# A change to a kernel

A Trainium2 kernel in raw Bass. Each change is traced through the code before it is run; then its result is given, and at the end why.

## The inputs

The reference program's inputs, by name, type and shape:

~~~text
x: float32 [32, 32, 128]
ctx_1024: float32 [32, 257, 128]
mask_BxSxS2_ik0: int32 [32, 32, 257]
mask_Bx1x1xS2_ik0: int32 [32, 1, 1, 257]
L0_xattn_Wq: float32 [128, 128]
L0_xattn_bq: float32 [128]
L0_xattn_Wk: float32 [128, 128]
L0_xattn_bk: float32 [128]
L0_xattn_Wv: float32 [128, 128]
L0_xattn_bv: float32 [128]
L0_xattn_Wo: float32 [128, 128]
L0_xattn_bo: float32 [128]
L0_attn_w_qkv: float32 [128, 384]
L0_attn_b_qkv: float32 [384]
L0_attn_w_proj: float32 [128, 128]
L0_attn_b_proj: float32 [128]
L0_ffn_ln_g: float32 [128]
L0_ffn_ln_b: float32 [128]
L0_ffn_abel_w: float32 [128, 128]
L0_ffn_abel_b: float32 [128]
L0_ffn_gate_w_moe: float32 [128, 8]
L0_ffn_gate_b_moe: float32 [8]
L0_ffn_w1: float32 [8, 128, 512]
L0_ffn_b1: float32 [8, 512]
L0_ffn_w2: float32 [8, 512, 128]
L0_ffn_b2: float32 [8, 128]
L0_ffn_gens: float32 [3, 128, 128]
L0_ffn_mix_w: float32 [256, 1]
L0_ffn_mix_b: float32 [1]
L1_xattn_Wq: float32 [128, 128]
L1_xattn_bq: float32 [128]
L1_xattn_Wk: float32 [128, 128]
L1_xattn_bk: float32 [128]
L1_xattn_Wv: float32 [128, 128]
L1_xattn_bv: float32 [128]
L1_xattn_Wo: float32 [128, 128]
L1_xattn_bo: float32 [128]
L1_attn_qK: float32 [128, 128]
L1_attn_qV: float32 [128, 128]
L1_attn_kK: float32 [128, 128]
L1_attn_kV: float32 [128, 128]
L1_attn_vK: float32 [128, 128]
L1_attn_vV: float32 [128, 128]
L1_attn_pK: float32 [128, 128]
L1_attn_pV: float32 [128, 128]
L1_attn_fK: float32 [512, 128]
L1_attn_fV: float32 [512, 128]
L1_ffn_router_w: float32 [8, 128]
L1_ffn_router_b: float32 [8]
L1_ffn_W: float32 [8, 128, 256]
L1_ffn_V: float32 [8, 128, 256]
L1_ffn_W_out: float32 [8, 256, 128]
~~~

## The kernel

This version passes the check below. Parts that the changes do not touch are left out, as marked.

~~~python
import concourse.bass as bass
from concourse import mybir
from contextlib import ExitStack
NB, NQ, NK, D = 32, 32, 257, 128
TOKENS = NB * NQ
P = 128
TILES = TOKENS // P
BPT = P // NQ
GROUPS = 2
TPG = TILES // GROUPS
GW = TPG * P
H, HD = 16, D // 16
HG = 4
HPG = H // HG
KC = NK // P
LAST = KC * P
NE, DF, DH = 8, 4 * D, 256
CAPACITY = 2 * 512 * 2 // NE
EPS = 1e-5
NEG = -1e30
SQUARINGS, ORDER = 3, 10
def perceiver(nc, io, out_d, stop_after=None):
    fp32, i32, u32 = mybir.dt.float32, mybir.dt.int32, mybir.dt.uint32
    ALU, ACT, AX = mybir.AluOpType, mybir.ActivationFunctionType, mybir.AxisListType.X
    ctx = ExitStack()
    with ctx:
        def sb(name, shape, dt=fp32):
            return ctx.enter_context(nc.sbuf_tensor(name, shape, dt))
# ... lines 29 to 45 left out
        def stage_of(name):
            stage, _, rest = name.partition("_")
            return (stage, rest) if rest in in_stages and stage in in_stages[rest] else (None, name)
        def sem(name):
            name = stage_of(name)[1]
            if name not in sems:
                sems[name] = ctx.enter_context(nc.semaphore(name))
            return sems[name]
        def nth(name, n):
            stage, rest = stage_of(name)
            if stage is not None:
                stages = list(in_stages[rest])
                n = n + sum(in_stages[rest][st] for st in stages[:stages.index(stage)])
            return sem(name), n
        x = sb("x", [P, TILES, D])
        res = sb("res", [P, TILES, D])
        h = sb("h", [P, TILES, D])
        hT = sb("hT", [P, TOKENS])
        qT = sb("qT", [P, TOKENS])
        kT = sb("kT", [P, TOKENS])
        oT = sb("oT", [P, TOKENS])
        aT = sb("aT", [P, TOKENS])
        r1 = sb("r1", [P, NB * KC * D])
        ctxT = sb("ctxT", [P, NB, NK])
        r3 = sb("r3", [P, 4096])
        r4 = sb("r4", [P, 4096])
        r5 = sb("r5", [P, 4096])
        r6 = sb("r6", [P, 4096])
        ctx_last = sb("ctx_last", [NB, D])
        ident = sb("ident", [P, P])
        ones = sb("ones", [P, P])
        blk = sb("blk", [P, HG, HPG])
        head_mask = sb("head_mask", [P, HPG])
        v_mask = sb("v_mask", [P, HG, HPG, HD])
# ... lines 80 to 94 left out
        cols = sb("cols", [P, 16])
# ... lines 96 to 134 left out
        w_e = sb("w_e", [P, 4, D])
        bo1_row = sb("bo1_row", [P, D])
        e_group16 = sb("e_group16", [4 * HG, BPT, HG])
        e_group = sb("e_group", [4 * HG, HG])
        e_last_in = sb("e_last_in", [P, 2, BPT * HG])
        e_v_last = sb("e_v_last", [BPT * HG, 2, D])
        e_p_last = sb("e_p_last", [P, BPT, BPT * HG])
        e_p_lastT = sb("e_p_lastT", [BPT * HG, 2, P])
# ... lines 143 to 145 left out
        e_inv = sb("e_inv", [P, BPT * HG])
# ... lines 147 to 152 left out
        bank = [ctx.enter_context(nc.psum_tensor(f"bank{i}", [P, 512], fp32)) for i in range(8)]
        ctx_keys = r1[:, :].rearrange("p (b c d) -> p b c d", b=NB, c=KC)
        BQ0, BV0, BQ, BK, BV, BK0, LN_G, LN_B, BQ1, BK1, BV1 = range(11)
        def group_bank(g, k):
            return bank[4 * g + k]
        def gx(t, g):
            return t[:, g * TPG:(g + 1) * TPG, :] if len(t.shape) == 3 else t[:, g * GW:(g + 1) * GW]
        step_count = {"v": 0, "g": 0, "a": 0}
        def link(eng, key, ins):
            step_count[key] += 1
            ins.then_inc(sem("step_" + key), 1)
            eng.wait_ge(sem("step_" + key), step_count[key])
        def k_heads(g):
            return (r4 if g == 0 else r5)[:, 0:TPG * 512].rearrange("p (j b n) -> p j b n", j=TPG, b=BPT)
        def v_heads(g):
            return (r4 if g == 0 else r5)[:, TPG * 512:2 * TPG * 512].rearrange("p (j b n) -> p j b n", j=TPG, b=BPT)
        def probs(g):
            return r3[:, g * 2048:(g + 1) * 2048].rearrange("p (a j n) -> p a j n", a=HG, j=TPG)
        def v_in(g):
            return r3[:, g * 2048:(g + 1) * 2048].rearrange("p (j b n) -> p j b n", j=TPG, b=BPT)
        def probsT(g):
            return r6[:, g * 2048:(g + 1) * 2048].rearrange("p (j a n) -> p j a n", j=TPG, a=HG)
        def b_probs(t):
            return r3[:, t * NK:(t + 1) * NK]
        def b_probsT(t):
            return r5[:, t * LAST:(t + 1) * LAST]
# ... lines 179 to 181 left out
        def in_slots(t, at, n):
            return [t[:, at + i * n:at + (i + 1) * n] for i in range(2)]
        e_k = [a.rearrange("p (b k) -> p b k", b=BPT) for a in in_slots(r1, 0, BPT * NK)]
        e_keep = [a.rearrange("p (b k) -> p b k", b=BPT) for a in in_slots(r1, 2 * BPT * NK, BPT * NK)]
        e_add = [a.rearrange("p (b k) -> p b k", b=BPT) for a in
                 (r1[:, 4 * BPT * NK:5 * BPT * NK], r6[:, 0:BPT * NK])]
        e_mask = [a.bitcast(i32).rearrange("p (b k) -> p b k", b=BPT) for a in in_slots(r6, BPT * NK, BPT * NK)]
        e_q = [a.rearrange("p (b h q) -> p b h q", b=BPT, h=HPG) for a in in_slots(res[:, :, :].rearrange("p t d -> p (t d)"), 0, 512)]
        e_probs = [(r3[:, b * HG * NK:(b + 1) * HG * NK] if b < 3 else r4[:, 0:HG * NK]).rearrange("p (g k) -> p g k", g=HG)
                   for b in range(BPT)]
        e_ctx = [a.rearrange("p (b k) -> p b k", b=BPT) for a in in_slots(r4, NK * HG, BPT * LAST)]
        e_v = [a.rearrange("p (b c d) -> p b c d", b=BPT, c=KC) for a in in_slots(r5, 0, BPT * LAST)]
        e_probsT = [a.rearrange("p (c g n) -> p c g n", c=KC, g=HG) for a in in_slots(r5, 2 * BPT * LAST, KC * 512)]
        e_inv_tok = aT[:, :].rearrange("p (s b n) -> p s b n", s=2, b=BPT)
        e_scale = h[:, 0:TPG, :].rearrange("p b (g q) -> p b g q", g=HPG)
        e_out = h[:, TPG:TILES, :].rearrange("p b (g q) -> p b g q", g=HPG)
# ... lines 198 to 203 left out
        before = r1[:, G0:G0 + P]
# ... lines 205 to 207 left out
        def patterns(g):
            return r3[:, g * 2048:g * 2048 + 1536].rearrange("p (j i n) -> p j i n", j=TPG, i=3)
        def p_probs(g):
            return r3[:, g * 2048:g * 2048 + 512].rearrange("p (j n) -> p j n", j=TPG)
        def f_probs(g):
            return (r4 if g == 0 else r5)[:, 0:2048].rearrange("p (j c n) -> p j c n", j=TPG, c=4)
        def silu_b(n):
            return r5[:, n * 512:(n + 1) * 512]
# ... lines 216 to 219 left out
        def hidden(slot):
            return (r3 if slot == 0 else r4)[:, :].rearrange("p (c n) -> p c n", c=4)
        block = ctx.enter_context(nc.Block())
        def w1_d(e):
            return io["L0_ffn_w1"].rearrange("e p f -> (e p) f")[bass.ds(e * D, D), :]
        def w2_d(e):
            return io["L0_ffn_w2"].rearrange("e f d -> (e f) d")[bass.ds(e * DF, DF), :].rearrange("(c p) d -> p c d", c=4)
        @block.sync
        def _(sp):
# ... lines 229 to 273 left out
            def load_expert(e, slot):
                sp.dma_start(w1[:, slot, :], w1_d(e)).then_inc(sem(f"d_w1_loaded{slot}"), 16)
                sp.dma_start(w2[:, slot, :, :], w2_d(e)).then_inc(sem(f"d_w2_loaded{slot}"), 16)
# ... lines 277 to 285 left out
            def load_mask(t, slot):
                src = io["mask_Bx1x1xS2_ik0"].rearrange("b a c k -> (a c) (b k)")[:, bass.ds(t * BPT * NK, BPT * NK)]
                sp.dma_start(r6[:, (1 + slot) * BPT * NK:(2 + slot) * BPT * NK].bitcast(i32),
                             src.broadcast_to([P, BPT * NK])).then_inc(sem(f"e_mask_loaded{slot}"), 16)
            sp.wait_ge(sem("d_done"), 1)
            load_mask(0, 0)
            load_mask(1, 1)
            with sp.Fori(1, TILES // 2) as pair_of_tiles:
                for slot in range(2):
                    t = 2 * pair_of_tiles + slot
                    sp.wait_ge(sem("e_prep"), t - 1)
                    load_mask(t, slot)
            def load_gated(e, slot):
                for i, name in enumerate(("W", "V")):
                    sp.dma_start(w1[:, slot, i * DH:(i + 1) * DH],
                                 io["L1_ffn_" + name].rearrange("e p f -> (e p) f")[bass.ds(e * D, D), :]).then_inc(sem(f"g_w1_loaded{slot}"), 16)
            def load_gated_out(e, slot):
                sp.dma_start(w2[:, slot, 0:2, :], io["L1_ffn_W_out"].rearrange("e f d -> (e f) d")[bass.ds(e * DH, DH), :]
                             .rearrange("(c p) d -> p c d", c=2)).then_inc(sem(f"g_w2_loaded{slot}"), 16)
# ... lines 305 to 318 left out
        def pool_rstd(gp, ph, g, n):
            gp.wait_ge(*nth(ph + "_var", g + 1))
            sl = slice(g * TPG, (g + 1) * TPG)
            mh = minus_half[:, 0:n * TPG].rearrange("p (n t) -> p n t", n=n)
            nc.gpsimd.tensor_tensor(rstd[:, 0:n, sl], var_eps[:, 0:n, sl], mh, ALU.pow).then_inc(sem(ph + "_rstd"), 1)
        def pool_add_row(gp, ph, g, row, loaded):
            gp.wait_ge(*nth(loaded[0], loaded[1]))
            gp.wait_ge(*nth(ph + "_h", g + 1))
            nc.gpsimd.tensor_tensor(gx(x, g), gx(x, g), row[:, :].unsqueeze(1).broadcast_to([P, TPG, D]), ALU.add).then_inc(sem(ph + "_x_bias"), 1)
# ... lines 328 to 346 left out
        def pool_inv_tok(gp, ph, g):
            gp.wait_ge(*nth(ph + "_inv", g + 1))
            for j in range(TPG):
                dst = h[:, g * TPG + j, :].rearrange("p (a h d) -> p a h d", a=HG, h=HPG)
                i = nc.gpsimd.tensor_copy(dst, head_inv[:, g, :, j * HPG:(j + 1) * HPG].unsqueeze(3).broadcast_to([P, HG, HPG, HD]))
            i.then_inc(sem(ph + "_inv_tok"), 1)
        @block.gpsimd
        def _(gp):
# ... lines 355 to 363 left out
            def keep(t, pattern, base, chan, fill, op=ALU.is_ge):
                link(gp, "g", nc.gpsimd.affine_select(out=t, in_=t, compare_op=op, fill=fill, base=base,
                                                      pattern=pattern, channel_multiplier=chan))
# ... lines 367 to 377 left out
            gp.sem_inc(sem("constants"), 1)
# ... lines 379 to 406 left out
            with gp.Fori(0, TILES // 2) as pair_of_tiles:
                for slot in range(2):
                    t = 2 * pair_of_tiles + slot
                    gp.wait_ge(sem("e_done"), t + 1)
                    gp.wait_ge(sem(f"e_mask_loaded{slot}"), 16 * (pair_of_tiles + 1))
                    nc.gpsimd.tensor_tensor(e_q[slot],
                                            qT[:, bass.ds(t * P, P)].rearrange("p (b q) -> p b q", b=BPT).unsqueeze(2).broadcast_to([P, BPT, HPG, NQ]),
                                            head_mask[:, :].unsqueeze(1).unsqueeze(3).broadcast_to([P, BPT, HPG, NQ]),
                                            ALU.mult)
                    nc.gpsimd.tensor_scalar(e_keep[slot], e_mask[slot], 0, 0.0, ALU.is_equal, ALU.is_equal)
                    nc.gpsimd.tensor_scalar(e_add[slot], e_mask[slot], 0, -10000.0 * HD ** 0.5, ALU.is_equal, ALU.mult)
                    nc.gpsimd.tensor_copy(e_ctx[slot], ctxT[:, bass.ds(BPT * t, BPT), 0:LAST])
                    nc.gpsimd.tensor_copy(e_last_in[:, slot, :].rearrange("p (b g) -> p b g", b=BPT),
                                          ctxT[:, bass.ds(BPT * t, BPT), LAST:NK].broadcast_to([P, BPT, HG])).then_inc(sem("e_prep"), 1)
                    for b in range(BPT):
                        gp.wait_ge(*nth("e_exp", BPT * t + (b + 1)))
                        nc.gpsimd.tensor_tensor(e_p_last[:, b, b * HG:(b + 1) * HG], e_probs[b][:, :, LAST:NK].rearrange("p g a -> p (g a)"),
                                                ones[:, 0:HG], ALU.mult).then_inc(sem("e_p_last"), 1)
                        gp.wait_ge(*nth("e_inv", BPT * t + (b + 1)))
                        nc.gpsimd.tensor_tensor(e_inv_tok[:, slot, b, :].rearrange("p (g f) -> p g f", g=HG),
                                                e_inv[:, b * HG:(b + 1) * HG].unsqueeze(2).broadcast_to([P, HG, NQ]),
                                                ones[:, :].rearrange("p (g f) -> p g f", g=HG), ALU.mult).then_inc(sem("e_inv_tok"), 1)
# ... lines 429 to 443 left out
        def dve_layer_norm(v, ph, g, src, twice=False):
            t0 = g * TPG
            for j in range(t0, t0 + TPG):
                i = nc.vector.bn_stats(stats[:, j, :], src[:, j, :])
            link(v, "v", i)
            for j in range(t0, t0 + TPG):
                i = nc.vector.bn_aggr(mean_var[:, j, :], stats[:, j, :])
            link(v, "v", i)
            var = mean_var[:, t0:t0 + TPG, 1:2].rearrange("p t a -> p (t a)")
            i = nc.vector.tensor_scalar(var_eps[:, 0, t0:t0 + TPG], var, EPS, None, ALU.add)
            if twice:
                i = nc.vector.tensor_scalar(var_eps[:, 1, t0:t0 + TPG], var, 1.0 + EPS, EPS * EPS, ALU.mult, ALU.add)
            i.then_inc(sem(ph + "_var"), 1)
        def dve_normalise(v, ph, g, src, twice=False):
            t0 = g * TPG
            v.wait_ge(*nth(ph + "_rstd", g + 1))
            for n, dst in (((0, res), (1, h)) if twice else ((0, h),)):
                for j in range(t0, t0 + TPG):
                    i = nc.vector.tensor_scalar(dst[:, j, :], src[:, j, :], mean_var[:, j, 0:1], rstd[:, n, j:j + 1],
                                                ALU.subtract, ALU.mult)
            i.then_inc(sem(ph + "_h"), 1)
        def pe_transpose_group(pe, g, src, k, ready):
            for s, n in ready:
                pe.wait_ge(*nth(s, n))
            for j in range(TPG):
                i = nc.tensor.transpose(group_bank(g, k)[:, j * P:(j + 1) * P], src[:, g * TPG + j, :], ident[:, :])
            return i
# ... lines 471 to 589 left out
        def _(pe):
            pe.wait_ge(sem("constants"), 1)
# ... lines 592 to 736 left out
            def up(e, slot, first):
                pe.wait_ge(*nth(f"d_w1_loaded{slot}", 8 * (e - slot) + 16))
                for n in range(8):
                    if not (first and n < 4):
                        pe.wait_ge(sem("d_gelu"), 8 * e + (n - 3))
                    c, g = n // GROUPS, n % GROUPS
                    nc.tensor.matmul(bank[n % 4][:, :], w1[:, slot, c * P:(c + 1) * P], gx(hT, g), start=True, stop=True).then_inc(sem("d_up"), 1)
# ... lines 744 to 775 left out
            for g in range(GROUPS):
                pe.wait_ge(*nth("e_hT", g + 1))
                nc.tensor.matmul(group_bank(g, 1)[:, :], w_e[:, 0, :], gx(hT, g), start=True, stop=True).then_inc(sem("e_q_p"), 1)
            pe.wait_ge(*nth("e_qT", GROUPS))
            def keys_values(t, slot):
                for b in range(BPT):
                    nc.tensor.matmul(bank[b][:, 0:NK], w_e[:, 1, :], ctxT[:, bass.ds(BPT * t + b, 1), :].rearrange("p a k -> p (a k)"),
                                     start=True, stop=True).then_inc(sem("e_k_p"), 1)
                pe.wait_ge(sem("e_prep"), t + 1)
                for b in range(BPT):
                    for c in range(KC):
                        i = nc.tensor.matmul(bank[5 + b // 2][:, ((b % 2) * KC + c) * D:((b % 2) * KC + c + 1) * D],
                                             e_ctx[slot][:, b, c * P:(c + 1) * P], w_e[:, 2, :], start=True, stop=True)
                    if b % 2:
                        i.then_inc(sem("e_v_p"), 1)
                pe.wait_ge(sem("e_done"), t + 2)
                nc.tensor.matmul(bank[4][0:BPT * HG, 0:D], e_last_in[:, slot, :], w_e[:, 2, :], start=True, stop=True).then_inc(sem("e_v_last_p"), 1)
            def scores(t, slot, b):
                if b == 0:
                    pe.wait_ge(sem("e_k"), BPT * t + BPT)
                else:
                    pe.wait_ge(sem("e_masked"), BPT * t + b)
                for g in range(HG):
                    i = nc.tensor.matmul(bank[g][:, 0:NK], e_q[slot][g * NQ:(g + 1) * NQ, b, :, :].rearrange("p h q -> p (h q)"),
                                         e_k[slot][g * NQ:(g + 1) * NQ, b, :], start=True, stop=True, tile_position=(g * NQ, 0))
                i.then_inc(sem("e_scores"), 1)
            def transpose_probs(t, slot, b):
                pe.wait_ge(*nth("e_exp", BPT * t + (b + 1)))
                if b == 0:
                    pe.wait_ge(*nth("e_v", 2 * t + 2))
                    pe.wait_ge(sem("e_v_last"), t + 1)
                else:
                    pe.wait_ge(sem("e_pT_a"), BPT * t + b)
                    pe.wait_ge(sem("e_pT_v"), BPT * t + b)
                for c in range(KC):
                    for g in range(HG):
                        i = nc.tensor.transpose(bank[5 + c][:, g * P:(g + 1) * P], e_probs[b][:, g, c * P:(c + 1) * P], ident[:, :])
                    i.then_inc(sem(f"e_pT{c}"), 1)
                pe.wait_ge(sem("e_p_last"), BPT * t + (b + 1))
                nc.tensor.transpose(bank[4][0:BPT * HG, P:2 * P], e_p_last[:, b, :], ident[:, :]).then_inc(sem("e_p_last_p"), 1)
            def outputs(t, slot, b):
                pe.wait_ge(sem("e_p_lastT"), BPT * t + (b + 1))
                pe.wait_ge(sem("e_pT_a"), BPT * t + (b + 1))
                pe.wait_ge(sem("e_pT_v"), BPT * t + (b + 1))
                nc.tensor.matmul(bank[7][:, b * P:(b + 1) * P], e_v_last[:, slot, :], e_p_lastT[:, b % 2, :], start=True, stop=False)
                for c in range(KC):
                    for g in range(HG):
                        i = nc.tensor.matmul(bank[7][g * NQ:(g + 1) * NQ, b * P:(b + 1) * P], e_v[slot][:, b, c, g * NQ:(g + 1) * NQ],
                                             e_probsT[b % 2][:, c, g, :], start=False, stop=c == KC - 1, tile_position=(0, g * NQ))
                i.then_inc(sem("e_out"), 1)
            with pe.Fori(0, TILES // 2) as pair_of_tiles:
                for slot in range(2):
                    t = 2 * pair_of_tiles + slot
                    keys_values(t, slot)
                    scores(t, slot, 0)
                    for b in range(1, BPT):
                        scores(t, slot, b)
                        transpose_probs(t, slot, b - 1)
                        outputs(t, slot, b - 1)
                    transpose_probs(t, slot, BPT - 1)
                    outputs(t, slot, BPT - 1)
                    pe.wait_ge(*nth("e_inv_tok", BPT * t + BPT))
                    for b in range(BPT):
                        i = nc.tensor.transpose(bank[4][:, b * P:(b + 1) * P], e_inv_tok[:, slot, b, :], ident[:, :])
                    i.then_inc(sem("e_inv_p"), 1)
# ... lines 841 to 960 left out
        def _(a_):
            def out_of_bank(dst, src, wait, done, bias=None, scale=None):
                a_.wait_ge(*nth(wait[0], wait[1]))
                if bias is None and scale is None:
                    i = nc.scalar.activation(dst, src, ACT.Copy)
                else:
                    i = nc.scalar.activation(dst, src, ACT.Identity, bias=bias if bias is not None else 0.0,
                                             scale=scale if scale is not None else 1.0)
                i.then_inc(sem(done), 1)
# ... lines 970 to 1040 left out
            def exps(t, slot, b):
                a_.wait_ge(sem("e_masked"), BPT * t + (b + 1))
                for g in range(HG):
                    n = b * HG + g
                    i = nc.scalar.activation(e_probs[b][:, g, :], e_probs[b][:, g, :], ACT.Exp, bias=e_nmax[:, n:n + 1], scale=HD ** -0.5,
                                             accum_out=e_sum[:, n:n + 1])
                i.then_inc(sem("e_exp"), 1)
            def probs_out(t, slot, b):
                a_.wait_ge(sem("e_pT0"), BPT * t + (b + 1))
                nc.scalar.activation(e_probsT[b % 2][:, 0, :, :], bank[5][:, :].rearrange("p (g n) -> p g n", g=HG), ACT.Copy).then_inc(sem("e_pT_a"), 1)
            with a_.Fori(0, TILES // 2) as pair_of_tiles:
                for slot in range(2):
                    t = 2 * pair_of_tiles + slot
                    for k in range(2):
                        a_.wait_ge(sem("e_v_p"), 2 * t + (k + 1))
                        nc.scalar.activation(e_v[slot][:, 2 * k:2 * k + 2, :, :], bank[5 + k][:, :].rearrange("p (b c d) -> p b c d", b=2, c=KC),
                                             ACT.Copy).then_inc(sem("e_v"), 1)
                    exps(t, slot, 0)
                    for b in range(1, BPT):
                        exps(t, slot, b)
                        probs_out(t, slot, b - 1)
                    probs_out(t, slot, BPT - 1)
            for g in range(GROUPS):
                a_.wait_ge(sem("e_done"), 2 + TPG * (g + 1))
                nc.scalar.activation(gx(oT, g), gx(oT, g), ACT.Identity, bias=cols[:, BV1:BV1 + 1]).then_inc(sem("e_obT"), 1)
            out_of_bank(w_bT[:, 0:3, :], bank[2][:, 0:3 * P].rearrange("p (i n) -> p i n", i=3), ("f_wT_p", 1), "f_wT")
            out_of_bank(f_kT, bank[3][:, :], ("f_wT_p", 2), "f_wT")
# ... lines 1068 to 1114 left out
        def _(v):
# ... lines 1116 to 1120 left out
            v.wait_ge(sem("constants"), 1)
# ... lines 1122 to 1225 left out
            v.sem_inc(sem("d_done"), 1)
            v.sem_inc(sem("e_done"), 2)
# ... lines 1228 to 1231 left out
            def masked(t, slot, b):
                v.wait_ge(sem("constants"), 1)
                v.wait_ge(*nth("e_scores", BPT * t + (b + 1)))
                for g in range(HG):
                    n = b * HG + g
                    i = nc.vector.tensor_tensor_reduce(out=e_probs[b][:, g, :], in0=bank[g][:, 0:NK], in1=e_add[slot][:, b, :], scale=1.0,
                                                       scalar=-3e38, op0=ALU.add, op1=ALU.max, accum_out=e_max[:, n:n + 1])
                i.then_inc(sem("e_max"), 1)
                v.wait_ge(sem("e_max"), BPT * t + (b + 1))
                nc.vector.tensor_scalar(e_nmax[:, b * HG:(b + 1) * HG], e_max[:, b * HG:(b + 1) * HG], -HD ** -0.5, None, ALU.mult).then_inc(sem("e_masked"), 1)
            def probs_in(t, slot, b):
                v.wait_ge(*nth("e_exp", BPT * t + (b + 1)))
                nc.vector.reciprocal(e_inv[:, b * HG:(b + 1) * HG], e_sum[:, b * HG:(b + 1) * HG]).then_inc(sem("e_inv"), 1)
                v.wait_ge(sem("e_pT1"), BPT * t + (b + 1))
                nc.vector.tensor_copy(e_probsT[b % 2][:, 1, :, :], bank[6][:, :].rearrange("p (g n) -> p g n", g=HG)).then_inc(sem("e_pT_v"), 1)
                v.wait_ge(sem("e_p_last_p"), BPT * t + (b + 1))
                nc.vector.tensor_copy(e_p_lastT[:, b % 2, :], bank[4][0:BPT * HG, P:2 * P]).then_inc(sem("e_p_lastT"), 1)
            with v.Fori(0, TILES // 2) as pair_of_tiles:
                for slot in range(2):
                    t = 2 * pair_of_tiles + slot
                    v.wait_ge(sem("e_prep"), t + 1)
                    for b in range(BPT):
                        v.wait_ge(*nth("e_k_p", BPT * t + (b + 1)))
                        nc.vector.scalar_tensor_tensor(e_k[slot][:, b, :], bank[b][:, 0:NK], cols[:, BK1:BK1 + 1], e_keep[slot][:, b, :],
                                                       ALU.add, ALU.mult).then_inc(sem("e_k"), 1)
                    v.wait_ge(sem("e_v_last_p"), t + 1)
                    nc.vector.tensor_tensor(e_v_last[:, slot, :].rearrange("p (g f) -> p g f", g=HG), bank[4][0:BPT * HG, 0:D].rearrange("p (g f) -> p g f", g=HG),
                                            e_group[:, :].unsqueeze(2).broadcast_to([BPT * HG, HG, NQ]), ALU.mult).then_inc(sem("e_v_last"), 1)
                    masked(t, slot, 0)
                    for b in range(1, BPT):
                        masked(t, slot, b)
                        probs_in(t, slot, b - 1)
                    probs_in(t, slot, BPT - 1)
                    v.wait_ge(sem("e_inv_p"), t + 1)
                    head = head_mask[:, :].unsqueeze(1).unsqueeze(3).broadcast_to([P, BPT, HPG, NQ])
                    nc.vector.tensor_tensor(e_scale, bank[4][:, :].rearrange("p (b h q) -> p b h q", b=BPT, h=HPG), head, ALU.mult).then_inc(sem("e_scale"), 1)
                    v.wait_ge(sem("e_scale"), t + 1)
                    nc.vector.tensor_tensor(e_out, bank[7][:, :].rearrange("p (b h q) -> p b h q", b=BPT, h=HPG), e_scale, ALU.mult).then_inc(sem("e_scaled"), 1)
                    v.wait_ge(sem("e_scaled"), t + 1)
                    nc.vector.tensor_reduce(oT[:, bass.ds(t * P, P)].rearrange("p (b q) -> p b q", b=BPT), e_out.rearrange("p b h q -> p b q h"),
                                            AX, ALU.add).then_inc(sem("e_done"), 1)
# ... lines 1273 to 1281 left out
            def negative_max(ph, kinds, tiles, scores_of, done):
                k0, k1 = kinds
                for t in tiles:
                    i = nc.vector.tensor_reduce(f_max[:, k0:k1, t:t + 1], scores_of(t), AX, ALU.max)
                link(v, "v", i)
                a, b = tiles[0], tiles[-1] + 1
                nc.vector.tensor_scalar(f_nmax[:, k0:k1, a:b], f_max[:, k0:k1, a:b], -D ** -0.5, None, ALU.mult).then_inc(sem(done), 1)
# ... lines 1289 to 1349 left out
            def gated_hidden(e, slot):
                for n in range(4):
                    c, g = n // GROUPS, n % GROUPS
                    v.wait_ge(sem("g_silu"), 4 * e + (n + 1))
                    nc.vector.tensor_tensor(hidden(slot)[:, c, g * GW:(g + 1) * GW], bank[2 * (n % 2)][:, :], silu_b(n), ALU.mult).then_inc(sem("g_hidden"), 1)
# ... lines 1355 to 1377 left out
_OUT = ((32, 32, 128), "float32")
def kernel(**inputs):
# ... lines 1380 to 1385 left out
    for name, value in inputs.items():
        a = _np.ascontiguousarray(value)
        arrays[f"in_{name}"] = a
        io[name] = nc.dram_tensor(f"in_{name}", a.shape, _mybir.dt.from_np(a.dtype), kind="ExternalInput").ap()
    out = nc.dram_tensor("out_0", _OUT[0], _mybir.dt.from_np(_np.dtype(_OUT[1])), kind="ExternalOutput").ap()
# ... lines 1391 to 1394 left out
~~~

## The check

Each version is built for the chip and then run in the instruction-level simulator with its race detector on. The run must end, and the outputs must be finite and agree with the reference within bounds. A version can fail by a data race, a semaphore race, a deadlock, NaN or inf, wrong values, a read of memory that it has not written, or a refusal by the build. The simulator fills memory that was never written with NaN and refuses most reads of bytes that still belong to an earlier tile. The race detector takes semaphore waits and drains, with what follows from them, as order. Queue order serves between TensorE's matmuls and transposes, except in the row-tile case below; on another engine it does not order a compute instruction's write after an earlier compute instruction's read, whatever the distance. It also counts as data races, when nothing orders them, two engines on one PSUM bank and 32-partition quadrant, reads included; two matmuls from different row tiles of one tiling mode into one bank and quadrant; and two Pool instructions in which different Q7 cores both read or both write the same 16 partitions, the cores being counted from each operand's start partition. A wait on an engine's compute instruction covers its earlier compute instructions. Most reads of SBUF or PSUM bytes last written under another tensor's name are refused, padding included.

## Change 1, to the kernel above

~~~diff
--- before.py
+++ after.py
@@ -157,6 +157,20 @@
             return bank[4 * g + k]
         def gx(t, g):
             return t[:, g * TPG:(g + 1) * TPG, :] if len(t.shape) == 3 else t[:, g * GW:(g + 1) * GW]
+        def first_batches(t):
+            return isinstance(t, int) and t == 0
+        def later(step, t, slot, b, n):
+            t, slot = (t, slot) if b + n < BPT else (t + 1, 1 - slot)
+            if not (isinstance(t, int) and t == TILES):
+                step(t, slot, (b + n) % BPT)
+        def over_batches(eng, step):
+            with eng.Fori(0, TILES // 2 - 1) as pair_of_tiles:
+                for slot in range(2):
+                    for b in range(BPT):
+                        step(2 * pair_of_tiles + slot, slot, b)
+            for slot in range(2):
+                for b in range(BPT):
+                    step(TILES - 2 + slot, slot, b)
         step_count = {"v": 0, "g": 0, "a": 0}
         def link(eng, key, ins):
             step_count[key] += 1
@@ -179,22 +193,18 @@
         b_last = r6[:, 0:TILES * NB].rearrange("p (t b) -> p t b", t=TILES)
         b_lastT = r6[0:NB, 512:512 + TILES * P].rearrange("p (t n) -> p t n", t=TILES)
         b_mask = r4[:, 0:TILES * NK].rearrange("p (t k) -> p t k", t=TILES)
-        def in_slots(t, at, n):
-            return [t[:, at + i * n:at + (i + 1) * n] for i in range(2)]
-        e_k = [a.rearrange("p (b k) -> p b k", b=BPT) for a in in_slots(r1, 0, BPT * NK)]
-        e_keep = [a.rearrange("p (b k) -> p b k", b=BPT) for a in in_slots(r1, 2 * BPT * NK, BPT * NK)]
-        e_add = [a.rearrange("p (b k) -> p b k", b=BPT) for a in
-                 (r1[:, 4 * BPT * NK:5 * BPT * NK], r6[:, 0:BPT * NK])]
-        e_mask = [a.bitcast(i32).rearrange("p (b k) -> p b k", b=BPT) for a in in_slots(r6, BPT * NK, BPT * NK)]
-        e_q = [a.rearrange("p (b h q) -> p b h q", b=BPT, h=HPG) for a in in_slots(res[:, :, :].rearrange("p t d -> p (t d)"), 0, 512)]
+        def ring(t, at, n):
+            return t[:, at:at + BPT * n].rearrange("p (b n) -> p b n", b=BPT)
+        e_k, e_keep, e_add = (ring(r1, i * BPT * NK, NK) for i in range(3))
+        e_q = ring(r1, 3 * BPT * NK, HG * P)
+        e_mask = [r6[:, i * BPT * NK:(i + 1) * BPT * NK].bitcast(i32).rearrange("p (b k) -> p b k", b=BPT) for i in range(2)]
+        e_ctx = ring(r6, 2 * BPT * NK, LAST)
         e_probs = [(r3[:, b * HG * NK:(b + 1) * HG * NK] if b < 3 else r4[:, 0:HG * NK]).rearrange("p (g k) -> p g k", g=HG)
                    for b in range(BPT)]
-        e_ctx = [a.rearrange("p (b k) -> p b k", b=BPT) for a in in_slots(r4, NK * HG, BPT * LAST)]
-        e_v = [a.rearrange("p (b c d) -> p b c d", b=BPT, c=KC) for a in in_slots(r5, 0, BPT * LAST)]
-        e_probsT = [a.rearrange("p (c g n) -> p c g n", c=KC, g=HG) for a in in_slots(r5, 2 * BPT * LAST, KC * 512)]
-        e_inv_tok = aT[:, :].rearrange("p (s b n) -> p s b n", s=2, b=BPT)
-        e_scale = h[:, 0:TPG, :].rearrange("p b (g q) -> p b g q", g=HPG)
-        e_out = h[:, TPG:TILES, :].rearrange("p b (g q) -> p b g q", g=HPG)
+        e_v = ring(r5, 0, LAST).rearrange("p b (c d) -> p b c d", c=KC)
+        e_probsT = [r5[:, (i + 1) * KC * 512:(i + 2) * KC * 512].rearrange("p (c g n) -> p c g n", c=KC, g=HG) for i in range(2)]
+        e_inv_tok = aT[:, 0:2 * P].rearrange("p (s n) -> p s n", s=2)
+        e_scaled = h[:, 0:2, :].rearrange("p s (h q) -> p s h q", h=HPG)
         F0 = 5 * BPT * NK
         w_v = r1[:, F0:F0 + 4 * D].rearrange("p (i d) -> p i d", i=4)
         f_k = r1[:, F0 + 4 * D:F0 + 8 * D].rearrange("p (i d) -> p i d", i=4)
@@ -285,15 +295,14 @@
                     sp.dma_start(w2[:, slot, :, :], w2_d(e + slot)).then_inc(sem(f"d_w2_loaded{slot}"), 16)
             def load_mask(t, slot):
                 src = io["mask_Bx1x1xS2_ik0"].rearrange("b a c k -> (a c) (b k)")[:, bass.ds(t * BPT * NK, BPT * NK)]
-                sp.dma_start(r6[:, (1 + slot) * BPT * NK:(2 + slot) * BPT * NK].bitcast(i32),
+                sp.dma_start(r6[:, slot * BPT * NK:(slot + 1) * BPT * NK].bitcast(i32),
                              src.broadcast_to([P, BPT * NK])).then_inc(sem(f"e_mask_loaded{slot}"), 16)
-            sp.wait_ge(sem("d_done"), 1)
             load_mask(0, 0)
             load_mask(1, 1)
             with sp.Fori(1, TILES // 2) as pair_of_tiles:
                 for slot in range(2):
                     t = 2 * pair_of_tiles + slot
-                    sp.wait_ge(sem("e_prep"), t - 1)
+                    sp.wait_ge(sem("e_prep"), BPT * t - BPT)
                     load_mask(t, slot)
             def load_gated(e, slot):
                 for i, name in enumerate(("W", "V")):
@@ -404,28 +413,33 @@
             for g in range(GROUPS):
                 pool_add_row(gp, "e", g, bo1_row, ("e_w_loaded", 16 * 8))
             gp.wait_ge(*nth("e_qT", GROUPS))
-            with gp.Fori(0, TILES // 2) as pair_of_tiles:
-                for slot in range(2):
-                    t = 2 * pair_of_tiles + slot
-                    gp.wait_ge(sem("e_done"), t + 1)
-                    gp.wait_ge(sem(f"e_mask_loaded{slot}"), 16 * (pair_of_tiles + 1))
-                    nc.gpsimd.tensor_tensor(e_q[slot],
-                                            qT[:, bass.ds(t * P, P)].rearrange("p (b q) -> p b q", b=BPT).unsqueeze(2).broadcast_to([P, BPT, HPG, NQ]),
-                                            head_mask[:, :].unsqueeze(1).unsqueeze(3).broadcast_to([P, BPT, HPG, NQ]),
-                                            ALU.mult)
-                    nc.gpsimd.tensor_scalar(e_keep[slot], e_mask[slot], 0, 0.0, ALU.is_equal, ALU.is_equal)
-                    nc.gpsimd.tensor_scalar(e_add[slot], e_mask[slot], 0, -10000.0 * HD ** 0.5, ALU.is_equal, ALU.mult)
-                    nc.gpsimd.tensor_copy(e_ctx[slot], ctxT[:, bass.ds(BPT * t, BPT), 0:LAST])
+            def prepare(t, slot, b):
+                if not first_batches(t):
+                    gp.wait_ge(sem("constants"), 1)
+                    gp.wait_ge(sem("e_scores"), HG * (BPT * t + (b - BPT + 1)))
+                if b == 0:
+                    gp.wait_ge(sem("constants"), 1)
+                    gp.wait_ge(sem(f"e_mask_loaded{slot}"), 8 * (t - slot) + 16)
+                nc.gpsimd.tensor_scalar(e_keep[:, b, :], e_mask[slot][:, b, :], 0, 0.0, ALU.is_equal, ALU.is_equal)
+                if b == 0:
                     nc.gpsimd.tensor_copy(e_last_in[:, slot, :].rearrange("p (b g) -> p b g", b=BPT),
-                                          ctxT[:, bass.ds(BPT * t, BPT), LAST:NK].broadcast_to([P, BPT, HG])).then_inc(sem("e_prep"), 1)
-                    for b in range(BPT):
-                        gp.wait_ge(*nth("e_exp", BPT * t + (b + 1)))
-                        nc.gpsimd.tensor_tensor(e_p_last[:, b, b * HG:(b + 1) * HG], e_probs[b][:, :, LAST:NK].rearrange("p g a -> p (g a)"),
-                                                ones[:, 0:HG], ALU.mult).then_inc(sem("e_p_last"), 1)
-                        gp.wait_ge(*nth("e_inv", BPT * t + (b + 1)))
-                        nc.gpsimd.tensor_tensor(e_inv_tok[:, slot, b, :].rearrange("p (g f) -> p g f", g=HG),
-                                                e_inv[:, b * HG:(b + 1) * HG].unsqueeze(2).broadcast_to([P, HG, NQ]),
-                                                ones[:, :].rearrange("p (g f) -> p g f", g=HG), ALU.mult).then_inc(sem("e_inv_tok"), 1)
+                                          ctxT[:, bass.ds(BPT * t, BPT), LAST:NK].broadcast_to([P, BPT, HG]))
+                nc.gpsimd.tensor_tensor(e_q[:, b, :].rearrange("p (g h q) -> p g h q", g=HG, h=HPG),
+                                        qT[:, bass.ds(t * P + b * NQ, NQ)].unsqueeze(1).unsqueeze(1).broadcast_to([P, HG, HPG, NQ]),
+                                        blk[:, :, :].unsqueeze(3).broadcast_to([P, HG, HPG, NQ]), ALU.mult)
+                nc.gpsimd.tensor_copy(e_ctx[:, b, :], ctxT[:, bass.ds(BPT * t + b, 1), 0:LAST].rearrange("p a k -> p (a k)")).then_inc(sem("e_prep"), 1)
+            def pool_step(t, slot, b):
+                gp.wait_ge(sem("e_exp"), BPT * t + (b + 1))
+                nc.gpsimd.tensor_tensor(e_p_last[:, b, b * HG:(b + 1) * HG], e_probs[b][:, :, LAST:NK].rearrange("p g a -> p (g a)"),
+                                        ones[:, 0:HG], ALU.mult).then_inc(sem("e_p_last"), 1)
+                gp.wait_ge(sem("e_inv"), BPT * t + (b + 1))
+                nc.gpsimd.tensor_tensor(e_inv_tok[:, b % 2, :].rearrange("p (g f) -> p g f", g=HG),
+                                        e_inv[:, b * HG:(b + 1) * HG].unsqueeze(2).broadcast_to([P, HG, NQ]),
+                                        v_mask[:, :, :, :].rearrange("p g h d -> p g (h d)"), ALU.mult).then_inc(sem("e_inv_tok"), 1)
+                later(prepare, t, slot, b, 3)
+            for b in range(3):
+                prepare(0, 0, b)
+            over_batches(gp, pool_step)
             for g in range(GROUPS):
                 pool_rstd(gp, "f", g, 2)
             for g in range(GROUPS):
@@ -777,67 +791,66 @@
                 pe.wait_ge(*nth("e_hT", g + 1))
                 nc.tensor.matmul(group_bank(g, 1)[:, :], w_e[:, 0, :], gx(hT, g), start=True, stop=True).then_inc(sem("e_q_p"), 1)
             pe.wait_ge(*nth("e_qT", GROUPS))
-            def keys_values(t, slot):
-                for b in range(BPT):
-                    nc.tensor.matmul(bank[b][:, 0:NK], w_e[:, 1, :], ctxT[:, bass.ds(BPT * t + b, 1), :].rearrange("p a k -> p (a k)"),
-                                     start=True, stop=True).then_inc(sem("e_k_p"), 1)
-                pe.wait_ge(sem("e_prep"), t + 1)
-                for b in range(BPT):
-                    for c in range(KC):
-                        i = nc.tensor.matmul(bank[5 + b // 2][:, ((b % 2) * KC + c) * D:((b % 2) * KC + c + 1) * D],
-                                             e_ctx[slot][:, b, c * P:(c + 1) * P], w_e[:, 2, :], start=True, stop=True)
-                    if b % 2:
-                        i.then_inc(sem("e_v_p"), 1)
-                pe.wait_ge(sem("e_done"), t + 2)
-                nc.tensor.matmul(bank[4][0:BPT * HG, 0:D], e_last_in[:, slot, :], w_e[:, 2, :], start=True, stop=True).then_inc(sem("e_v_last_p"), 1)
+            def keys(t, slot, b):
+                if not (first_batches(t) and b == 0):
+                    pe.wait_ge(sem("e_v"), BPT * t + b)
+                nc.tensor.matmul(bank[4][:, 0:NK], w_e[:, 1, :], ctxT[:, bass.ds(BPT * t + b, 1), :].rearrange("p a k -> p (a k)"),
+                                 start=True, stop=True).then_inc(sem("e_k_p"), 1)
+            def values(t, slot, b):
+                pe.wait_ge(sem("e_prep"), BPT * t + (b + 1))
+                pe.wait_ge(sem("e_k"), BPT * t + (b + 1))
+                for c in range(KC):
+                    i = nc.tensor.matmul(bank[4][:, c * D:(c + 1) * D], e_ctx[:, b, c * P:(c + 1) * P], w_e[:, 2, :], start=True, stop=True)
+                i.then_inc(sem("e_v_p"), 1)
+            def last_values(t, slot, b):
+                if b == 0:
+                    nc.tensor.matmul(bank[7][0:BPT * HG, 3 * P:4 * P], e_last_in[:, slot, :], w_e[:, 2, :], start=True, stop=True).then_inc(sem("e_v_last_p"), 1)
             def scores(t, slot, b):
-                if b == 0:
-                    pe.wait_ge(sem("e_k"), BPT * t + BPT)
-                else:
+                pe.wait_ge(sem("e_k"), BPT * t + (b + 1))
+                if not (first_batches(t) and b == 0):
                     pe.wait_ge(sem("e_masked"), BPT * t + b)
                 for g in range(HG):
-                    i = nc.tensor.matmul(bank[g][:, 0:NK], e_q[slot][g * NQ:(g + 1) * NQ, b, :, :].rearrange("p h q -> p (h q)"),
-                                         e_k[slot][g * NQ:(g + 1) * NQ, b, :], start=True, stop=True, tile_position=(g * NQ, 0))
-                i.then_inc(sem("e_scores"), 1)
+                    nc.tensor.matmul(bank[g][:, 0:NK], e_q[:, b, g * P:(g + 1) * P], e_k[:, b, :], start=True, stop=True).then_inc(sem("e_scores"), 1)
             def transpose_probs(t, slot, b):
-                pe.wait_ge(*nth("e_exp", BPT * t + (b + 1)))
-                if b == 0:
-                    pe.wait_ge(*nth("e_v", 2 * t + 2))
-                    pe.wait_ge(sem("e_v_last"), t + 1)
-                else:
-                    pe.wait_ge(sem("e_pT_a"), BPT * t + b)
-                    pe.wait_ge(sem("e_pT_v"), BPT * t + b)
+                pe.wait_ge(sem("e_p_last"), BPT * t + (b + 1))
+                if not (first_batches(t) and b == 0):
+                    pe.wait_ge(sem("e_done"), BPT * t + b)
+                nc.tensor.transpose(bank[7][0:BPT * HG, 2 * P:3 * P], e_p_last[:, b, :], ident[:, :]).then_inc(sem("e_p_last_p"), 1)
+                pe.wait_ge(sem("e_exp"), BPT * t + (b + 1))
                 for c in range(KC):
+                    if not (first_batches(t) and b == 0):
+                        pe.wait_ge(sem(("e_pT_a", "e_pT_v")[c]), BPT * t + b)
                     for g in range(HG):
                         i = nc.tensor.transpose(bank[5 + c][:, g * P:(g + 1) * P], e_probs[b][:, g, c * P:(c + 1) * P], ident[:, :])
                     i.then_inc(sem(f"e_pT{c}"), 1)
-                pe.wait_ge(sem("e_p_last"), BPT * t + (b + 1))
-                nc.tensor.transpose(bank[4][0:BPT * HG, P:2 * P], e_p_last[:, b, :], ident[:, :]).then_inc(sem("e_p_last_p"), 1)
             def outputs(t, slot, b):
+                if first_batches(t) and b == 0:
+                    pe.wait_ge(sem("e_v_last"), 1)
+                nc.tensor.matmul(bank[7][:, 0:P], e_v_last[:, slot, :], e_p_lastT[:, b % 2, :], start=True, stop=False)
+                pe.wait_ge(sem("e_v"), BPT * t + (b + 1))
+                for c in range(KC):
+                    pe.wait_ge(sem(("e_pT_a", "e_pT_v")[c]), BPT * t + (b + 1))
+                    for g in range(HG):
+                        nc.tensor.matmul(bank[7][g * NQ:(g + 1) * NQ, 0:P], e_v[:, b, c, g * NQ:(g + 1) * NQ],
+                                         e_probsT[b % 2][:, c, g, :], start=False, stop=c == KC - 1, tile_position=(0, g * NQ))
+                pe.wait_ge(sem("e_inv_tok"), BPT * t + (b + 1))
+                nc.tensor.transpose(bank[7][:, P:2 * P], e_inv_tok[:, b % 2, :], ident[:, :]).then_inc(sem("e_out"), 1)
+            def pe_step(t, slot, b):
+                later(scores, t, slot, b, 1)
+                later(keys, t, slot, b, 2)
+                transpose_probs(t, slot, b)
+                later(values, t, slot, b, 2)
                 pe.wait_ge(sem("e_p_lastT"), BPT * t + (b + 1))
-                pe.wait_ge(sem("e_pT_a"), BPT * t + (b + 1))
-                pe.wait_ge(sem("e_pT_v"), BPT * t + (b + 1))
-                nc.tensor.matmul(bank[7][:, b * P:(b + 1) * P], e_v_last[:, slot, :], e_p_lastT[:, b % 2, :], start=True, stop=False)
-                for c in range(KC):
-                    for g in range(HG):
-                        i = nc.tensor.matmul(bank[7][g * NQ:(g + 1) * NQ, b * P:(b + 1) * P], e_v[slot][:, b, c, g * NQ:(g + 1) * NQ],
-                                             e_probsT[b % 2][:, c, g, :], start=False, stop=c == KC - 1, tile_position=(0, g * NQ))
-                i.then_inc(sem("e_out"), 1)
-            with pe.Fori(0, TILES // 2) as pair_of_tiles:
-                for slot in range(2):
-                    t = 2 * pair_of_tiles + slot
-                    keys_values(t, slot)
-                    scores(t, slot, 0)
-                    for b in range(1, BPT):
-                        scores(t, slot, b)
-                        transpose_probs(t, slot, b - 1)
-                        outputs(t, slot, b - 1)
-                    transpose_probs(t, slot, BPT - 1)
-                    outputs(t, slot, BPT - 1)
-                    pe.wait_ge(*nth("e_inv_tok", BPT * t + BPT))
-                    for b in range(BPT):
-                        i = nc.tensor.transpose(bank[4][:, b * P:(b + 1) * P], e_inv_tok[:, slot, b, :], ident[:, :])
-                    i.then_inc(sem("e_inv_p"), 1)
+                if b == 2:
+                    later(last_values, t, slot, b, 2)
+                outputs(t, slot, b)
+            for b in range(2):
+                keys(0, 0, b)
+                if b == 0:
+                    last_values(0, 0, 0)
+                values(0, 0, b)
+            scores(0, 0, 0)
+            over_batches(pe, pe_step)
             for g in range(GROUPS):
                 pe.wait_ge(*nth("e_obT", g + 1))
                 for j in range(TPG):
@@ -1038,30 +1051,29 @@
                 out_of_bank(gx(hT, g), group_bank(g, 0)[:, :], ("e_hT_p", g + 1), "e_hT")
             for g in range(GROUPS):
                 out_of_bank(gx(qT, g), group_bank(g, 1)[:, :], ("e_q_p", g + 1), "e_qT", bias=cols[:, BQ1:BQ1 + 1])
-            def exps(t, slot, b):
+            def values_out(t, slot, b):
+                a_.wait_ge(sem("e_v_p"), BPT * t + (b + 1))
+                nc.scalar.activation(e_v[:, b, :, :], bank[4][:, 0:LAST].rearrange("p (c d) -> p c d", c=KC), ACT.Copy).then_inc(sem("e_v"), 1)
+            def exps(t, slot, b, groups):
                 a_.wait_ge(sem("e_masked"), BPT * t + (b + 1))
-                for g in range(HG):
+                for g in groups:
                     n = b * HG + g
                     i = nc.scalar.activation(e_probs[b][:, g, :], e_probs[b][:, g, :], ACT.Exp, bias=e_nmax[:, n:n + 1], scale=HD ** -0.5,
                                              accum_out=e_sum[:, n:n + 1])
-                i.then_inc(sem("e_exp"), 1)
-            def probs_out(t, slot, b):
+                if g == HG - 1:
+                    i.then_inc(sem("e_exp"), 1)
+            def act_step(t, slot, b):
+                later(lambda *at: exps(*at, (0, 1)), t, slot, b, 1)
                 a_.wait_ge(sem("e_pT0"), BPT * t + (b + 1))
                 nc.scalar.activation(e_probsT[b % 2][:, 0, :, :], bank[5][:, :].rearrange("p (g n) -> p g n", g=HG), ACT.Copy).then_inc(sem("e_pT_a"), 1)
-            with a_.Fori(0, TILES // 2) as pair_of_tiles:
-                for slot in range(2):
-                    t = 2 * pair_of_tiles + slot
-                    for k in range(2):
-                        a_.wait_ge(sem("e_v_p"), 2 * t + (k + 1))
-                        nc.scalar.activation(e_v[slot][:, 2 * k:2 * k + 2, :, :], bank[5 + k][:, :].rearrange("p (b c d) -> p b c d", b=2, c=KC),
-                                             ACT.Copy).then_inc(sem("e_v"), 1)
-                    exps(t, slot, 0)
-                    for b in range(1, BPT):
-                        exps(t, slot, b)
-                        probs_out(t, slot, b - 1)
-                    probs_out(t, slot, BPT - 1)
-            for g in range(GROUPS):
-                a_.wait_ge(sem("e_done"), 2 + TPG * (g + 1))
+                later(lambda *at: exps(*at, (2, 3)), t, slot, b, 1)
+                later(values_out, t, slot, b, 2)
+            values_out(0, 0, 0)
+            values_out(0, 0, 1)
+            exps(0, 0, 0, range(HG))
+            over_batches(a_, act_step)
+            for g in range(GROUPS):
+                a_.wait_ge(sem("e_done"), BPT * TPG * (g + 1))
                 nc.scalar.activation(gx(oT, g), gx(oT, g), ACT.Identity, bias=cols[:, BV1:BV1 + 1]).then_inc(sem("e_obT"), 1)
             out_of_bank(w_bT[:, 0:3, :], bank[2][:, 0:3 * P].rearrange("p (i n) -> p i n", i=3), ("f_wT_p", 1), "f_wT")
             out_of_bank(f_kT, bank[3][:, :], ("f_wT_p", 2), "f_wT")
@@ -1223,53 +1235,57 @@
             for g in range(GROUPS):
                 nc.vector.tensor_tensor(gx(x, g), gx(x, g), gx(mixed, g), ALU.add).then_inc(sem("d_x"), 1)
             v.wait_ge(*nth("d_x", GROUPS))
-            v.sem_inc(sem("d_done"), 1)
-            v.sem_inc(sem("e_done"), 2)
             for g in range(GROUPS):
                 dve_layer_norm(v, "e", g, x)
             for g in range(GROUPS):
                 dve_normalise(v, "e", g, x)
+            def keys_out(t, slot, b):
+                v.wait_ge(sem("e_prep"), BPT * t + (b + 1))
+                v.wait_ge(sem("e_k_p"), BPT * t + (b + 1))
+                nc.vector.scalar_tensor_tensor(e_k[:, b, :], bank[4][:, 0:NK], cols[:, BK1:BK1 + 1], e_keep[:, b, :], ALU.add, ALU.mult).then_inc(sem("e_k"), 1)
+                nc.vector.tensor_scalar(e_add[:, b, :], e_keep[:, b, :], 1.0, 10000.0 * HD ** 0.5, ALU.subtract, ALU.mult).then_inc(sem("e_add"), 1)
             def masked(t, slot, b):
-                v.wait_ge(sem("constants"), 1)
-                v.wait_ge(*nth("e_scores", BPT * t + (b + 1)))
                 for g in range(HG):
                     n = b * HG + g
-                    i = nc.vector.tensor_tensor_reduce(out=e_probs[b][:, g, :], in0=bank[g][:, 0:NK], in1=e_add[slot][:, b, :], scale=1.0,
+                    v.wait_ge(sem("constants"), 1)
+                    if g == 0:
+                        v.wait_ge(sem("e_add"), BPT * t + (b + 1))
+                    v.wait_ge(sem("e_scores"), HG * (BPT * t + b) + (g + 1))
+                    i = nc.vector.tensor_tensor_reduce(out=e_probs[b][:, g, :], in0=bank[g][:, 0:NK], in1=e_add[:, b, :], scale=1.0,
                                                        scalar=-3e38, op0=ALU.add, op1=ALU.max, accum_out=e_max[:, n:n + 1])
                 i.then_inc(sem("e_max"), 1)
                 v.wait_ge(sem("e_max"), BPT * t + (b + 1))
                 nc.vector.tensor_scalar(e_nmax[:, b * HG:(b + 1) * HG], e_max[:, b * HG:(b + 1) * HG], -HD ** -0.5, None, ALU.mult).then_inc(sem("e_masked"), 1)
-            def probs_in(t, slot, b):
-                v.wait_ge(*nth("e_exp", BPT * t + (b + 1)))
+            def last_values_out(t, slot, b):
+                if b == 0:
+                    v.wait_ge(sem("e_v_last_p"), t + 1)
+                    nc.vector.tensor_tensor(e_v_last[:, slot, :].rearrange("p (g f) -> p g f", g=HG),
+                                            bank[7][0:BPT * HG, 3 * P:4 * P].rearrange("p (g f) -> p g f", g=HG),
+                                            e_group[:, :].unsqueeze(2).broadcast_to([BPT * HG, HG, NQ]), ALU.mult).then_inc(sem("e_v_last"), 1)
+            def dve_step(t, slot, b):
+                later(masked, t, slot, b, 1)
+                v.wait_ge(sem("e_exp"), BPT * t + (b + 1))
                 nc.vector.reciprocal(e_inv[:, b * HG:(b + 1) * HG], e_sum[:, b * HG:(b + 1) * HG]).then_inc(sem("e_inv"), 1)
+                later(keys_out, t, slot, b, 2)
+                v.wait_ge(sem("e_p_last_p"), BPT * t + (b + 1))
+                nc.vector.tensor_copy(e_p_lastT[:, b % 2, :], bank[7][0:BPT * HG, 2 * P:3 * P]).then_inc(sem("e_p_lastT"), 1)
                 v.wait_ge(sem("e_pT1"), BPT * t + (b + 1))
                 nc.vector.tensor_copy(e_probsT[b % 2][:, 1, :, :], bank[6][:, :].rearrange("p (g n) -> p g n", g=HG)).then_inc(sem("e_pT_v"), 1)
-                v.wait_ge(sem("e_p_last_p"), BPT * t + (b + 1))
-                nc.vector.tensor_copy(e_p_lastT[:, b % 2, :], bank[4][0:BPT * HG, P:2 * P]).then_inc(sem("e_p_lastT"), 1)
-            with v.Fori(0, TILES // 2) as pair_of_tiles:
-                for slot in range(2):
-                    t = 2 * pair_of_tiles + slot
-                    v.wait_ge(sem("e_prep"), t + 1)
-                    for b in range(BPT):
-                        v.wait_ge(*nth("e_k_p", BPT * t + (b + 1)))
-                        nc.vector.scalar_tensor_tensor(e_k[slot][:, b, :], bank[b][:, 0:NK], cols[:, BK1:BK1 + 1], e_keep[slot][:, b, :],
-                                                       ALU.add, ALU.mult).then_inc(sem("e_k"), 1)
-                    v.wait_ge(sem("e_v_last_p"), t + 1)
-                    nc.vector.tensor_tensor(e_v_last[:, slot, :].rearrange("p (g f) -> p g f", g=HG), bank[4][0:BPT * HG, 0:D].rearrange("p (g f) -> p g f", g=HG),
-                                            e_group[:, :].unsqueeze(2).broadcast_to([BPT * HG, HG, NQ]), ALU.mult).then_inc(sem("e_v_last"), 1)
-                    masked(t, slot, 0)
-                    for b in range(1, BPT):
-                        masked(t, slot, b)
-                        probs_in(t, slot, b - 1)
-                    probs_in(t, slot, BPT - 1)
-                    v.wait_ge(sem("e_inv_p"), t + 1)
-                    head = head_mask[:, :].unsqueeze(1).unsqueeze(3).broadcast_to([P, BPT, HPG, NQ])
-                    nc.vector.tensor_tensor(e_scale, bank[4][:, :].rearrange("p (b h q) -> p b h q", b=BPT, h=HPG), head, ALU.mult).then_inc(sem("e_scale"), 1)
-                    v.wait_ge(sem("e_scale"), t + 1)
-                    nc.vector.tensor_tensor(e_out, bank[7][:, :].rearrange("p (b h q) -> p b h q", b=BPT, h=HPG), e_scale, ALU.mult).then_inc(sem("e_scaled"), 1)
-                    v.wait_ge(sem("e_scaled"), t + 1)
-                    nc.vector.tensor_reduce(oT[:, bass.ds(t * P, P)].rearrange("p (b q) -> p b q", b=BPT), e_out.rearrange("p b h q -> p b q h"),
-                                            AX, ALU.add).then_inc(sem("e_done"), 1)
+                v.wait_ge(sem("e_out"), BPT * t + (b + 1))
+                if b == 2:
+                    later(last_values_out, t, slot, b, 2)
+                nc.vector.tensor_copy(e_scaled[:, 0, :, :], bank[7][:, P:2 * P].rearrange("p (h q) -> p h q", h=HPG)).then_inc(sem("e_scale"), 1)
+                v.wait_ge(sem("e_scale"), BPT * t + (b + 1))
+                nc.vector.tensor_tensor(e_scaled[:, 1, :, :], bank[7][:, 0:P].rearrange("p (h q) -> p h q", h=HPG), e_scaled[:, 0, :, :],
+                                        ALU.mult).then_inc(sem("e_scaled"), 1)
+                v.wait_ge(sem("e_scaled"), BPT * t + (b + 1))
+                nc.vector.tensor_reduce(oT[:, bass.ds(t * P + b * NQ, NQ)], e_scaled[:, 1, :, :].rearrange("p h q -> p q h"),
+                                        AX, ALU.add).then_inc(sem("e_done"), 1)
+            keys_out(0, 0, 0)
+            keys_out(0, 0, 1)
+            last_values_out(0, 0, 0)
+            masked(0, 0, 0)
+            over_batches(v, dve_step)
             for g in range(GROUPS):
                 v.wait_ge(*nth("e_x_bias", g + 1))
                 v.wait_ge(*nth("e_projected", g + 1))
~~~

### Trace

**1. Hunks, in order.**
- Helpers `first_batches`, `later`, `over_batches`: the loop covers tiles 0..5, with tiles 6 and 7 unrolled; n is the running batch number 4t+b.
- Buffers: `e_k`, `e_keep`, `e_add`, `e_q` become four-batch rings in r1; masks and `e_ctx` go to r6, `e_v` and `e_probsT` to r5, `e_inv_tok` to aT, `e_scaled` to h.
- Sync: the `d_done` wait is dropped; mask reuse waits `e_prep` at BPT*t-BPT.
- Pool: `prepare` per batch, three ahead; `e_last_in` is written only at b == 0.
- PE: keys and values through bank 4, scores in 0..3, probabilities in 5 and 6, the rest in bank 7, with new prologue order.
- ACT: `values_out`, split `exps`. DVE: `keys_out`, `last_values_out`, `dve_step`; initial increments of `d_done` and `e_done` are removed.

**2. Layout.** r1 has 32*2*128 = 8192 columns. The three NK rings end at 3084, and `e_q` ends at 3084+2048 = 5132, below F0 = 5140. In r6 the masks end at 2056 and `e_ctx` at 3080. In r5 `e_v` ends at 1024 and the two `e_probsT` slots at 3072. All fit. Score matmuls write 257 columns, below the 512 of a bank.

**3. Sync.** Can the early masks hit live r6? `load_mask(0, 0)` now follows the left-out tail of expert loads. Users of r6 in stage d are not printed, so this stays undecided. For reuse, t=2 waits `e_prep` 4, meaning batches 0..3 have read slot 0. Its consumer waits 8*(2-0)+16 = 32, the second load. At t=7, slot 1, the wait is 64 = 4 loads of 16. The counts are right.

**4. Pool rings.** In the loop at t=0,b=0, `later(prepare, ..., 3)` prepares batch 3 and waits `e_scores` 4*(3-4+1)=0. At batch 4 the wait is 4, so batch 0's scores are finished. `e_scores` covers `e_k`; does it cover the later `e_add` instruction that also reads `e_keep`? Batch 4 is prepared in pool step 1, after `e_inv` 2, a later DVE instruction, which covers it. `e_inv_tok[b % 2]` for n is written after `e_exp` n+1; the transpose that last read that slot belongs to n-2. DVE emits `e_inv` n only after dve step n-1, which waited `e_out` n, so that transpose is finished.

**5. PE prologue.** The lines are `keys(0, 0, b)`, then `if b == 0: last_values(0, 0, 0)`, then `values(0, 0, b)`. `keys` with integer t=0,b=0 skips its only wait. `last_values` contains no wait; its matmul reads `e_last_in[:, slot, :]`. `values` holds the first `pe.wait_ge(sem("e_prep"), ...)`, but it stands after that matmul. Before the prologue PE has waited only `e_qT` at GROUPS.

**6. Who writes those bytes?** Pool's `prepare(0, 0, 0)` copies `ctxT[..., LAST:NK]` into `e_last_in[:, 0, :]`, announced by the `e_prep` increment at the end of `prepare`. Pool also waits `e_qT`, then the mask, then runs a 257-element `tensor_scalar`, and only then that copy. PE after `e_qT` has one 257-column matmul. Does any earlier wait order the copy before the read? `e_qT` comes from ACT and precedes both. The old code had `pe.wait_ge(sem("e_prep"), t + 1)` ahead of the same read; that wait has moved behind it. The Trainium skill's overview states that engines are independent and synchronise only through semaphores, so nothing orders this pair.

**7. State of the bytes.** `e_last_in` is its own tensor, `sb("e_last_in", [P, 2, BPT * HG])`, and in the printed code that copy is its only writer. A memset in left-out constants code cannot be excluded. Without one, the read meets never-written NaN bytes. By the skill's TensorE page a cold matmul takes about (219+N)/1.2 ns, near 400 ns for 257 columns, and the next one issues after about 214 ns. Pool's page gives software dispatch and at least about one cycle per element for each operation, and its copy waits behind the 257-element one. The read very likely comes first.

**8. Later `last_values`.** At b=2 the tile t+1 column is used after `values(n+1)`-style calls: `later(values, t, slot, 2, 2)` waits `e_prep` for batch 4(t+1)+0+1 just before. Only the prologue instance is exposed.

**9. Bank 4.** keys n+2 waits `e_v` n+2, so ACT has drained values n+1. `values` waits `e_k`, so DVE has drained the keys. The cycle closes.

**10. Bank 7.** `transpose_probs` n waits `e_done` n before it writes. PE waits `e_p_lastT` before further writes, and DVE reads again only after `e_out`. Do the accumulation bits survive? The K=16 `start=True` matmul follows the last-values matmul, and the accumulating matmuls follow it with no clearing write between; the `e_inv_tok` transpose comes after them. Closed.

**11. `e_v_last` wait.** `first_batches(t) and b == 0` in `outputs` never holds, since the loop t is an expression. Does the read race? PE has waited `e_p_lastT` 1, and DVE issued `last_values_out(0,0,0)` earlier, so that wait covers it.

**12. Deadlock.** Step n on PE needs `e_k` n+2 from DVE step n-1, `e_p_last` n+1 from Pool after `exps(n)` in ACT step n-1, and `e_prep` n+3 from Pool step n-1. None depends on a later PE action. The prologue also advances: keys 1 waits `e_v` 1, which ACT gives after values 0. At the end `e_done` reaches 32 = BPT*TPG*2.

**13. Forecast.** The one certain defect is the prologue `last_values(0, 0, 0)` ahead of any `e_prep` wait. The same missing order is a race with Pool's write, but that write comes later; what is met first is a read of `e_last_in` bytes nobody has written. A report as a data race is the nearest alternative, also if r6 is live in stage d.

Verdict before the run: it reads memory that it has not written, or goes out of bounds (chance of passing: 4 in 100).

### Result

The version read memory that it had not written, or went out of bounds.

~~~text
RuntimeError: Attempt to read data for sbuf tensor e_last_in (id: 85) accessed memory that's uninitialized
~~~

## Trying a fix

Steps 5 to 7 found this fault: the message's `e_last_in` is read by prologue `last_values(0, 0, 0)` before any `e_prep` wait. A repair must place that read behind `e_prep` 1; `values(0, 0, 0)` already holds the wait. Step 8 clears the later calls.

~~~diff
--- before.py
+++ after.py
@@ -847,7 +847,7 @@
             for b in range(2):
                 keys(0, 0, b)
+                values(0, 0, b)
                 if b == 0:
                     last_values(0, 0, 0)
-                values(0, 0, b)
             scores(0, 0, 0)
             over_batches(pe, pe_step)
~~~

`values(0, 0, 0)` waits `e_prep` 1, whose increment follows Pool's copy into slot 0, so the read is ordered and written. The swap closes no cycle: `values` needs only `keys_out(0, 0, 0)` and Pool's first batch, and DVE asks for `e_v_last_p` after both `keys_out` calls, while `keys(0, 0, 1)` needs only ACT's `e_v` 1. Counts and space stay unchanged. The remaining risk is a hidden fault: r6 in stage d, or another left-out user of a reassigned buffer. Chance of passing: 77 in 100.

The patched version passed the check.

The run confirms that the read of `e_last_in` now follows its writer; the patched version was not run on a chip. The patch cures the fault. The first last-key matmul gives up its place ahead of `values(0, 0, 0)` and so also follows the `e_k` 1 wait, which it does not need; a wait for `e_prep` 1 directly before `last_values(0, 0, 0)` is another place to mend.

## Why change 1 failed

The deciding rule comes from the Trainium skill's overview: engines run in parallel and synchronise only through semaphores. Before the change, `pe.wait_ge(sem("e_prep"), t + 1)` stood in `keys_values` ahead of this matmul and protected it. On a chip (not run) the missing order is real: the matmul can take stale bytes into tile 0's last-key values.

The trace in hindsight. The forecast was right. Steps 5 to 7 decided it.

Step 5 is false in "PE has waited only `e_qT` at GROUPS": the printed PE code also waits `constants` 1 and `e_hT` 1 and 2. None of them covers Pool's copy, so the finding stands. Step 4 is off by one in "DVE emits `e_inv` n only after dve step n-1" if n is a count: Pool waits `e_inv` n+1, which DVE step n gives after step n-1 waited `e_out` n, and the conclusion holds. Step 8 mislabels the call: at b = 2 `later(values, t, slot, 2, 2)` is values for batch n+2 = 4(t+1), and 4(t+1)+1 is the `e_prep` count it waits for, not a batch; the cover is as stated.

Step 7 takes the page's latency for a single bf16 matmul as that of this fp32 matmul; the missing order does not rest on that figure. The result settles step 7's doubt about a left-out memset: the bytes had no earlier writer. Step 3 rested on left-out lines; the patched version also lacks the `d_done` wait, and it passed, so the check found no race on r6 there. The second report named, a race on the same pair, is removed by the same reorder.

To carry over. When a block is split into per-batch helpers and given a hand-written prologue, check for each helper without a wait of its own that some wait which covers its operands comes before it in the prologue, as well as in the loop.
